# A change to a kernel

A Trainium2 kernel in raw Bass. Each change is traced through the code before it is run; then its result is given, and at the end why.

## The inputs

From the reference program:

~~~python
kernel_name = 'mk_seq_preln_d1_jaxref_r4_3fe075'
~~~

The reference program's inputs, by name, type and shape:

~~~text
L0_attn_inputs: float32 [16, 512, 256]
L0_attn_W_qkv: float32 [256, 4096]
L0_attn_W_out: float32 [2048, 256]
L0_ffn_U1: float32 [256, 64]
L0_ffn_V1: float32 [64, 1024]
L0_ffn_b1: float32 [1024]
L0_ffn_U2: float32 [1024, 64]
L0_ffn_V2: float32 [64, 256]
L0_ffn_b2: float32 [256]
~~~

## The kernel

This version passes the check below. Parts that the changes do not touch are left out, as marked.

~~~python
from contextlib import ExitStack
import concourse.bass as bass
from concourse import mybir
F32 = mybir.dt.float32
F16 = mybir.dt.float16
BF16 = mybir.dt.bfloat16
ALU = mybir.AluOpType
ACT = mybir.ActivationFunctionType
P = 128
D = 256
DC = D // P
S = 512
T = S // P
HD = 64
KV = 16
QD = 2 * KV * HD
KD = KV * HD
FF = 1024
FC = FF // P
RANK = 64
RING = 8
SEG = 5
AUG = 10
AUG0, MAX0 = 64, 96
ATT = 7
EPS = 1e-5
W_SCALE, WO_SCALE, FFN_SCALE = 16.0, 32.0, 8.0
Q_OUT = 1.0 / (W_SCALE * 8.0)
KV_OUT = 1.0 / W_SCALE
SCORE_BLOCKS = [[(0, 0, 0, 512)], [(1, 0, 0, 512)],
                [(0, 1, 0, 384), (0, 3, 384, 128)], [(1, 1, 0, 384), (1, 3, 384, 128)],
                [(0, 2, 0, 256), (1, 2, 256, 256)]]
P_AT = {(h, kt): (n, off) for n, blocks in enumerate(SCORE_BLOCKS) for h, kt, off, _ in blocks}
MAX_BLOCKS = [[(0, 3, 0)], [(0, 2, 0), (0, 0, 384)], [(0, 1, 0), (1, 1, 256)],
              [(1, 3, 0)], [(1, 2, 0), (1, 0, 384)]]
K_DMAS, Q_DMAS = 6, 4
MAX_SEG, K_SEG, V_SEG, O_SEG = 2, 0, 4, 4
OUT_RING, OUT_GROUP, OUT_LAG, OUT_SEG = 8, 4, 12, 4
X_LOAD = 1
# ... lines 40 to 44 left out
LN2_AT = {(9 + t, 2): t for t in range(T)}
LN2_T_AT = {(9 + t, 3): t for t in range(T)}
U1_AT = {(9 + t, 4): t for t in range(T)}
H_PAIRS = {(13, 1): 0, (15, 1): 1, (1, 1): 2, (3, 1): 3}
SPLIT_PAIRS = {(13, 2): 0, (15, 2): 1, (1, 2): 2, (3, 2): 3}
U2_PAIRS = {(14, 3): 0, (0, 3): 1, (2, 3): 2, (4, 3): 3}
QF_AT, Y_AT, STORE_AT = (5, 0), (5, 3), 5
X_PAIRS = {(15, 3): 0, (15, 4): 1}
def before(s, n, lag):
    return divmod(SEG * s + n - lag, SEG)
def q_segment(s):
    return 2 if s % 2 else 1
def q_lag(s):
    return 1
def k_lag(s):
    return 1
def v_lag(s):
    return 1 if s >= 8 else 0
SKIP_BANK = (6, 7)
# ... lines 64 to 92 left out
BANKS = 3
PROJ = {use: k % BANKS for k, use in enumerate(projection_order())}
MULTIPLES = (1, 2, 4, 8, 16, 32, 64, 80, 128, 192)
FREE = 1
FIRST, MID, LAST, TAIL = "first", "mid", "last", "tail"
def steps(mode):
    return range(STORE_AT + 1) if mode == TAIL else range(KV)
class Count:
    def __init__(self, i, regs=None, times=1, plus=0):
        self.i, self.regs, self.times, self.plus = i, regs, times, plus
    def __add__(self, n):
        return Count(self.i, self.regs, self.times, self.plus + n)
    __radd__ = __add__
    def __sub__(self, n):
        return self + -n
    def __mul__(self, n):
        return Count(self.i, self.regs, self.times * n, self.plus * n)
    __rmul__ = __mul__
    def __gt__(self, n):
        return bool(self.regs) or self.value() > n
    def value(self):
        return self.i * self.times + self.plus
def out_use(s):
    return (s - OUT_LAG) % KV // OUT_GROUP, (s - OUT_LAG) % KV % OUT_GROUP
def out_before(i, s):
    kv = s - ATT - 1
    return 16 * i + (kv - OUT_RING) // OUT_GROUP * OUT_GROUP + OUT_GROUP
def out_in(mode, s):
    return mode in (FIRST, MID) if s >= OUT_LAG else mode in (MID, LAST)
def in_stage(mode, s, lag):
    return s >= lag if mode == FIRST else s < lag if mode == LAST else mode == MID
def layer(nc, x, w_qkv, w_out, u1, v1, b1, u2, v2, b2, k_aug, q_aug, ident_d, ident_b_d, causal_d, out):
    B = x.shape[0]
    ctx = ExitStack()
    with ctx:
        def sb(name, shape, dt):
            return ctx.enter_context(nc.sbuf_tensor(name, shape, dt))
        def psum(name):
            return ctx.enter_context(nc.psum_tensor(name, [P, 512], F32))
        def sem(name):
            return ctx.enter_context(nc.semaphore(name))
        wqkv = [sb(f"wqkv_{p}", [P, DC, QD + 2 * KD], F16) for p in ("hi", "lo")]
        wo = [sb(f"wo_{p}", [P, KV, D], F16) for p in ("hi", "lo")]
# ... lines 136 to 159 left out
        ot = sb("o_t", [P, OUT_RING, 2, S], F16)
# ... lines 161 to 166 left out
        bst = sb("bn_stats", [P, T, 6], F32)
        agg = sb("bn_aggr", [P, T, 2], F32)
# ... lines 169 to 171 left out
        xacc = sb("x_acc", [P, T, D], F32)
        x2 = sb("x2_rows", [P, T, D], F32)
        bst2 = sb("bn_stats2", [P, T, 6], F32)
        agg2 = sb("bn_aggr2", [P, T, 2], F32)
        veps2 = sb("var_eps2", [P, T], F32)
# ... lines 177 to 179 left out
        h_f = sb("h_f32", [P, 2, S], F32)
        q_sum = sb("ffn_q_sum", [P, S], F32)
# ... lines 182 to 185 left out
        score_bank = [psum("scores0"), psum("scores1")]
        max_bank = [psum("max_scores0"), psum("max_scores1")]
        o_bank = psum("o_acc")
        proj_bank = [psum(f"proj{b}") for b in range(BANKS)]
# ... lines 190 to 192 left out
        xres_in, y_out = [sem(f"xres_in{t}") for t in range(T)], sem("y_out")
# ... lines 194 to 197 left out
        ot_in = [sem("ot_in0"), sem("ot_in1")]
        pe_scores, pe_max, pe_av, pe_m = sem("pe_scores"), sem("pe_max"), sem("pe_av"), sem("pe_m")
        pe_ln1, pe_ln2, pe_q, pe_k, pe_v = sem("pe_ln1"), sem("pe_ln2"), sem("pe_q"), sem("pe_k"), sem("pe_v")
        pe_op, pe_pp, pe_h, pe_u2, pe_y = sem("pe_op"), sem("pe_pp"), sem("pe_h"), sem("pe_u2"), sem("pe_y")
        hi_q, hi_k, hi_v, hi_o, hi_m = sem("hi_q"), sem("hi_k"), sem("hi_v"), sem("hi_o"), sem("hi_m")
        hi_ln1, hi_ln2, hi_pp, hi_qf = sem("hi_ln1"), sem("hi_ln2"), sem("hi_pp"), sem("hi_qf")
        exp_done, hi_p, lo_p = sem("exp_done"), sem("hi_p"), sem("lo_p")
        gelu_done, hi_h, lo_h = sem("gelu_done"), sem("hi_h"), sem("lo_h")
        u_acc = sem("ffn_q_sum_done")
        max_done, lo_q, lo_k, lo_v, lo_o, lo_m = sem("max_done"), sem("lo_q"), sem("lo_k"), sem("lo_v"), sem("lo_o"), sem("lo_m")
# ... lines 208 to 211 left out
        acc_done, st2, ag2, ve2, rs2, x2n_done = sem("acc_done"), sem("ln2_stats"), sem("ln2_aggr"), sem("ln2_veps"), sem("ln2_rstd"), sem("ln2_done")
        gate = sem("gate")
        block = ctx.enter_context(nc.Block())
        def at(count):
            if not isinstance(count, Count):
                return count
            if not count.regs:
                return count.value()
            if not count.plus:
                return count.regs[count.times]
            count.regs["eng"].reg_add(count.regs["target"], count.regs[count.times], count.plus)
            return count.regs["target"]
        def max_place(s, n):
            return max_bank[(SEG * s + n) % 2], 2
        def iterations(name, eng, body):
            body(Count(0), FIRST)
            for i in range(1, B):
                body(Count(i), MID)
            body(Count(B), LAST)
            body(Count(B + 1), TAIL)
        def ffn_batch(i, s):
            return i - 1 if s >= 8 else i - 2
        def ffn_in(i, s):
            return 0 <= ffn_batch(i, s).value() < B
        def x_src(b):
            return x[b].rearrange("(t p) d -> p t d", p=P)
        @block.sync
        def _(sp):
            sp.sem_inc(y_out, FREE)
            stage = [qa, qb]
            sp.dma_start(xt[:, :, :], x_src(0)).then_inc(x_in, 16)
# ... lines 243 to 324 left out
        def _(pe):
# ... lines 326 to 329 left out
            def mm(out_ap, lhs, rhs, start, stop):
                return nc.tensor.matmul(out_ap, lhs, rhs, start=start, stop=stop, skip_group_check=True)
            def split_mm(out_ap, lhs, rhs, first=True, last=True):
                mm(out_ap, lhs[1], rhs[0], first, False)
                mm(out_ap, lhs[0], rhs[1], False, False)
                return mm(out_ap, lhs[0], rhs[0], False, last)
            pe.wait_ge(ident_in, 16)
            def transpose_x(b, pair):
                bank = proj_bank[PROJ["x", pair]]
                if pair == 0:
                    pe.wait_ge(xn_done, at(T * (b + 1)))
                for c in range(DC):
                    for t in range(2):
                        col = (c * 2 + t) * P
                        last = nc.tensor.transpose(bank[:, col:col + P], xt[:, 2 * pair + t, c * P:(c + 1) * P], ident[:, :])
                last.then_inc(pe_ln1, 1)
# ... lines 346 to 349 left out
            def body(i, mode):
                def next_proj(use, semaphore, count):
                    b = PROJ[use]
                    if b in proj_free:
                        read, times = proj_free[b]
                        pe.wait_ge(read, at(times))
                    proj_free[b] = (semaphore, count)
                    return proj_bank[b]
                def scores(s, n):
                    a = i * KV + s - ATT
                    r = (s - ATT) % RING
                    if n == 0:
                        if (s - ATT) % 4 == 0:
                            q4 = (s - ATT) // 4
                            pe.wait_ge(m_in[q4 % 2], at(32 * (2 * i + q4 // 2 + 1)))
                    if SEG * a + n - 1 > 0:
                        pe.wait_ge(exp_done, at(SEG * a + n - 1))
                    bank = score_bank[(SEG * s + n) % 2]
                    for h, kt, off, width in SCORE_BLOCKS[n]:
                        keys = slice(kt * P, (kt + 1) * P)
                        o = bank[:, off:off + width]
                        mm(o, ka[:, r, keys], qa[:, r, h, kt * P:S], True, False)
                        mm(o[:, 0:P], causal[:, S - P:S], ident_b[:, :], False, False)
                        last = mm(o, kb[:, r, keys], qb[:, r, h, kt * P:S], False, True)
                    last.then_inc(pe_scores, 1)
# ... lines 375 to 391 left out
                def transpose_max(s):
                    gr = i * 4 + (s - 6) // 4
                    bank = next_proj(("max", s), lo_m, gr + 1)
                    pe.wait_ge(max_done, at(4 * SEG * (gr + 1)))
                    nc.tensor.transpose(bank[0:8 * T, 0:P], mcol[:, (s - 6) // 4 % 2, :, :].rearrange("p c t -> p (c t)"),
                                        ident[:, :]).then_inc(pe_m, 1)
# ... lines 398 to 416 left out
                def project(bank, col, semaphore):
                    for c in range(DC):
                        last = split_mm(bank[:, :], [w[:, c, col:col + P] for w in wqkv],
                                        [v[:, c, :] for v in xnt], c == 0, c == DC - 1)
                    last.then_inc(semaphore, 1)
                def project_v(s):
                    t, half = s % 8, s // 8
                    bank = next_proj(("v", s), lo_v, i * 8 + half * 4 + t + 1)
                    col = QD + KD + half * 512
                    for c in range(DC):
                        last = split_mm(bank[:, :], [v[:, c, t * P:(t + 1) * P] for v in xnt],
                                        [w[:, c, col:col + 512] for w in wqkv], c == 0, c == DC - 1)
                    last.then_inc(pe_v, 1)
                def project_out(s):
                    group, t = out_use(s)
                    bank = next_proj(("out", s), acc_done, 16 * i + s - OUT_LAG + 1)
                    if t == 0:
                        for slot in range(2):
                            pe.wait_ge(ot_in[slot], at(16 * (8 * i + (s - OUT_LAG) // 2 + 2)))
                    for k in range(OUT_GROUP):
                        kv = OUT_GROUP * group + k
                        last = split_mm(bank[:, 0:D], [ot[:, kv % OUT_RING, part, t * P:(t + 1) * P] for part in range(2)],
                                        [w[:, kv, :] for w in wo], k == 0, k == OUT_GROUP - 1)
                    last.then_inc(pe_op, 1)
                def transpose_x2(t):
                    u = (i - 1) * 4 + t
                    bank = next_proj(("ln2", t), lo_ln2, u + 1)
                    pe.wait_ge(x2n_done, at(u + 1))
                    for c in range(DC):
                        last = nc.tensor.transpose(bank[:, c * P:(c + 1) * P], x2n[:, c * P:(c + 1) * P], ident[:, :])
                    last.then_inc(pe_ln2, 1)
                def ffn_p(t):
                    u = (i - 1) * 4 + t
                    bank = next_proj(("p", t), lo_pp, u + 1)
                    pe.wait_ge(lo_ln2, at(u + 1))
                    for c in range(DC):
                        last = split_mm(bank[0:RANK, 0:P], [w[:, c, :] for w in u1s],
                                        [v[:, c, :] for v in x2nt], c == 0, c == DC - 1)
                    last.then_inc(pe_pp, 1)
                def ffn_h(f, pair):
                    for c in (2 * pair, 2 * pair + 1):
                        bank = next_proj(("h", c), gelu_done, f * FC + c + 1)
                        if c == 0:
                            pe.wait_ge(lo_pp, at(4 * (f + 1)))
                        mm(bank[:, :], v1s[1][:, c * P:(c + 1) * P], pp[:, :], True, False)
                        mm(bank[:, :], v1s[0][:, c * P:(c + 1) * P], pp[:, :], False, True).then_inc(pe_h, 1)
                def ffn_u2(f, pair):
                    bank = next_proj(("u", pair), u_acc, f * 4 + pair + 1)
                    for c in (2 * pair, 2 * pair + 1):
                        pe.wait_ge(hi_h, at(f * FC + c + 1))
                        mm(bank[:, :], u2s[:, c, :], h_hi[:, c % 2, :], c % 2 == 0, False)
                        pe.wait_ge(lo_h, at(f * FC + c + 1 + FREE))
                        mm(bank[:, :], u2s[:, c, :], h_lo[:, c % 2, :], False, c % 2 == 1).then_inc(pe_u2, 1)
                def ffn_y(f, pair):
                    bank = next_proj(("y", pair), y_done, 2 * f + pair + 1 + FREE)
                    if pair == 0:
                        pe.wait_ge(lo_qf, at(f + 1 + FREE))
                    for t in range(2):
                        tok = slice((2 * pair + t) * P, (2 * pair + t + 1) * P)
                        last = split_mm(bank[:, t * D:(t + 1) * D], [qf_hi[:, tok], qf_lo[:, tok]],
                                        [v[:, :] for v in v2s])
                    last.then_inc(pe_y, 1)
                for s in steps(mode):
                    if mode == FIRST and s == 2:
# ... lines 481 to 483 left out
                        pe.wait_ge(const_in, 64)
                    if mode == FIRST and s == 8:
                        pe.wait_ge(set_done, 1)
                    for n in range(SEG):
                        if in_stage(mode, s, ATT):
                            scores(s, n)
                        if (s, n) in H_PAIRS and ffn_in(i, s):
                            ffn_h(ffn_batch(i, s), H_PAIRS[s, n])
                        if n == MAX_SEG and s % 4 == 2 and in_stage(mode, s, 6):
                            transpose_max(s)
                        if in_stage(mode, s, 2):
                            max_scores(s, n)
                        if (s, n) in X_PAIRS and mode in (FIRST, MID):
                            pair = X_PAIRS[s, n]
                            next_proj(("x", pair), lo_ln1, 2 * (i + 1) + pair + 1)
                            transpose_x(i + 1, pair)
                        if n == K_SEG and s % 2 == 1 and mode in (FIRST, MID):
                            pair = (s - 1) // 2
                            project(next_proj(("k", s), lo_k, i * (KV // 2) + pair + 1), QD + pair * P, pe_k)
                        if n == OUT_SEG and out_in(mode, s):
                            project_out(s)
                        if n == q_segment(s) and mode in (FIRST, MID):
                            if s == 0:
                                pe.wait_ge(lo_ln1, at(2 * (i + 1)))
                            project(next_proj(("q", s), lo_q, i * KV + s + 1), s * P, pe_q)
                        if n in (1, 3) and in_stage(mode, s, ATT + 1):
# ... lines 510 to 513 left out
                            project_v(s)
                        if (s, n) in U1_AT and mode != FIRST:
                            ffn_p(U1_AT[s, n])
                        if (s, n) == Y_AT and ffn_in(i, s):
                            ffn_y(ffn_batch(i, s), 0)
                            ffn_y(ffn_batch(i, s), 1)
                        if (s, n) in U2_PAIRS and ffn_in(i, s):
                            ffn_u2(ffn_batch(i, s), U2_PAIRS[s, n])
            iterations("pe", pe, body)
        @block.scalar
        def _(act):
            def copy(out_ap, in_ap, scale=1.0):
                return nc.scalar.activation(out_ap, in_ap, ACT.Copy, scale=scale)
            for c, stage in enumerate((qa, qb)):
# ... lines 528 to 530 left out
            def high_x(b, pair):
                act.wait_ge(pe_ln1, at(2 * b + pair + 1))
                copy(xnt[0][:, :, pair * 256:(pair + 1) * 256],
                     proj_bank[PROJ["x", pair]][:, :].rearrange("p (c q) -> p c q", c=DC)).then_inc(hi_ln1, 1)
            high_x(0, 0)
            high_x(0, 1)
            act.wait_ge(w_in[2], 32)
            for half in range(2):
                last = copy(wo[0][:, half * KV // 2:(half + 1) * KV // 2, :], staged_wo[half], WO_SCALE)
            last.then_inc(split_hi, 1)
            act.wait_ge(w_in[3], 96)
            small = p_hi[:, :, :, :].rearrange("p a b c -> p (a b c)").bitcast(F32)
# ... lines 543 to 548 left out
            def body(i, mode):
                def proj(*use):
                    return proj_bank[PROJ[use]]
                def exponentiate(s, n):
                    count = SEG * (i * KV + s - ATT) + n
                    act.wait_ge(pe_scores, at(count + 1))
                    back = 2 if s == 0 and n < 2 else 3
                    if count - back + 1 > 0:
                        act.wait_ge(lo_p, at(count - back + 1))
                    k = SEG * s + n
                    nc.scalar.activation(p_f[:, k % 3, :], score_bank[k % 2][:, :], ACT.Exp).then_inc(exp_done, 1)
                def high_p(s, n):
                    a = i * KV + s - ATT
                    act.wait_ge(exp_done, at(SEG * a + n + 1))
                    if n == 0:
                        if 2 * (a - 1) > 0:
                            act.wait_ge(pe_av, at(2 * (a - 1)))
                    k = (SEG * s + n) % (SEG * KV)
                    copy(p_hi[:, s % 2, n, :], p_f[:, k % 3, :]).then_inc(hi_p, 1)
                def high_k(s):
                    act.wait_ge(pe_k, at(i * (KV // 2) + (s + 1) // 2))
                    landed = K_DMAS * 16 * (2 * i + (s - 3) // RING + 1)
                    if landed > 0:
                        act.wait_ge(kdup_in[(s - 3) % RING // 2], at(landed))
                    copy(ks[0][:, :], proj("k", s)[:, :], KV_OUT).then_inc(hi_k, 1)
                def high_q(s):
                    g = i * KV + s
                    act.wait_ge(pe_q, at(g + 1))
                    landed = Q_DMAS * 16 * (2 * i + (s - 2) // RING + 1)
                    if landed > 0:
                        act.wait_ge(qdup_in[(s - 2) % RING], at(landed))
                    copy(qs[0][:, s % 2, :], proj("q", s)[:, :], Q_OUT).then_inc(hi_q, 1)
                for s in steps(mode):
# ... lines 582 to 584 left out
                    for n in range(SEG):
# ... lines 586 to 627 left out
                        if mode != FIRST:
                            if (s, n) in LN2_T_AT:
                                u = (i - 1) * 4 + LN2_T_AT[s, n]
                                act.wait_ge(pe_ln2, at(u + 1 + FREE))
                                act.wait_ge(pe_pp, at(u + FREE))
                                copy(x2nt[0][:, :, :], proj("ln2", LN2_T_AT[s, n])[:, 0:D].rearrange("p (c q) -> p c q", c=DC)).then_inc(hi_ln2, 1)
                        if ffn_in(i, s):
                            f = ffn_batch(i, s)
                            if (s, n) in H_PAIRS:
                                for c in (2 * H_PAIRS[s, n], 2 * H_PAIRS[s, n] + 1):
                                    act.wait_ge(pe_h, at(f * FC + c + 1 + FREE))
                                    act.wait_ge(lo_h, at(f * FC + max(c - 1, 0) + FREE))
                                    nc.scalar.activation(h_f[:, c % 2, :], proj("h", c)[:, :], ACT.Gelu_apprx_tanh,
                                                         bias=b1c[:, c:c + 1], scale=1.0 / FFN_SCALE).then_inc(gelu_done, 1)
                            if (s, n) == QF_AT:
                                act.wait_ge(u_acc, at((f + 1) * 4))
                                copy(qf_hi, q_sum[:, :], 1.0 / FFN_SCALE).then_inc(hi_qf, 1)
                        if n == V_SEG and s % 8 < 4 and mode in (FIRST, MID):
                            t, half = s % 8, s // 8
                            act.wait_ge(pe_v, at(i * 8 + half * 4 + t + 1))
                            if 2 * (i * KV + (0 if half else -8)) > 0:
                                act.wait_ge(pe_av, at(2 * (i * KV + (0 if half else -8))))
                            copy(v_hi[:, t, half * 8:(half + 1) * 8, 0:HD],
                                 proj("v", s)[:, :].rearrange("p (k d) -> p k d", d=HD), KV_OUT).then_inc(hi_v, 1)
                        if (s, n) in U1_AT and mode != FIRST:
                            t = U1_AT[s, n]
                            act.wait_ge(pe_pp, at((i - 1) * 4 + t + 1 + FREE))
                            if t == 0:
                                act.wait_ge(pe_h, at((i - 1) * FC + FREE))
                            copy(pp[0:RANK, t * P:(t + 1) * P], proj("p", t)[0:RANK, 0:P], 1.0 / FFN_SCALE).then_inc(hi_pp, 1)
            iterations("act", act, body)
        @block.vector
        def _(dve):
            def low(out_ap, bank, high, scale):
                return nc.vector.scalar_tensor_tensor(out=out_ap, in0=bank, scalar=scale, in1=high,
                                                      op0=ALU.mult, op1=ALU.subtract)
# ... lines 664 to 703 left out
            def low_x(b, pair):
                dve.wait_ge(hi_ln1, at(2 * b + pair + 1))
                cols = slice(pair * 256, (pair + 1) * 256)
                low(xnt[1][:, :, cols], proj_bank[PROJ["x", pair]][:, :].rearrange("p (c q) -> p c q", c=DC),
                    xnt[0][:, :, cols], 1.0).then_inc(lo_ln1, 1)
# ... lines 709 to 711 left out
            def body(i, mode):
                def proj(*use):
                    return proj_bank[PROJ[use]]
                def maxima(s, n):
# ... lines 716 to 721 left out
                    for h, qt, off in MAX_BLOCKS[n]:
                        bank = max_place(s, n)[0][:, off:off + (qt + 1) * P]
                        col = 2 * ((s - 2) % 4) + h
                        last = nc.vector.tensor_tensor_reduce(
                            out=bank, in0=bank, in1=causal[:, (T - 1 - qt) * P:S], scale=1.0, scalar=-3e38,
                            op0=ALU.add, op1=ALU.max, accum_out=mcol[:, (s - 2) // 4 % 2, col, qt:qt + 1])
                    last.then_inc(max_done, 1)
                def add_out(to, s, of):
                    t = out_use(s)[1]
                    nc.vector.scalar_tensor_tensor(out=to[:, t, :], in0=proj("out", s)[:, 0:D], scalar=1.0 / WO_SCALE,
                                                   in1=of[:, t, :], op0=ALU.mult, op1=ALU.add).then_inc(acc_done, 1)
                def normalise(s, h):
                    a = i * KV + s - ATT - 1
                    dve.wait_ge(pe_av, at(2 * a + h + 1))
                    o = o_bank[:, 0:T * (HD + 1)].rearrange("p (t c) -> p t c", t=T)
                    nc.vector.reciprocal(rden[:, h, :], o[:, :, HD]).then_inc(recip_done, 1)
                    if h == 0:
                        if a > 1:
                            dve.wait_ge(lo_o, at(a - 1))
                    dve.wait_ge(recip_done, at(2 * a + h + 1))
                    nc.vector.tensor_tensor(o_f[:, (s - ATT - 1) % 2, :, h * HD:(h + 1) * HD], o[:, :, 0:HD],
                                            rden[:, h, :].unsqueeze(2).to_broadcast([P, T, HD]),
                                            ALU.mult).then_inc(o_done, 1)
                for s in steps(mode):
                    g = i * KV + s
                    for n in range(SEG):
# ... lines 748 to 768 left out
                        if n == K_SEG + k_lag(s) and s % 2 == 1 and mode in (FIRST, MID):
                            dve.wait_ge(hi_k, at(i * (KV // 2) + (s + 1) // 2))
                            low(ks[1][:, :], proj("k", s)[:, :], ks[0][:, :], KV_OUT).then_inc(lo_k, 1)
                        if n == q_segment(s) + q_lag(s) and mode in (FIRST, MID):
                            dve.wait_ge(hi_q, at(g + 1))
                            low(qs[1][:, s % 2, :], proj("q", s)[:, :], qs[0][:, s % 2, :], Q_OUT).then_inc(lo_q, 1)
                        if (s, n) in X_PAIRS and mode in (FIRST, MID):
                            low_x(i + 1, X_PAIRS[s, n])
                        if n == OUT_SEG and out_in(mode, s):
                            group, t = out_use(s)
                            dve.wait_ge(pe_op, at(16 * i + s - OUT_LAG + 1))
                            if group == 0:
                                dve.wait_ge(xres_in[t], at(16 * (i + 1)))
                                add_out(xacc, s, xacc)
                            elif group < KV // OUT_GROUP - 1:
                                add_out(xacc, s, xacc)
                            else:
                                if t == 0:
                                    dve.wait_ge(y_out, at(16 * (i - 1) + FREE))
                                add_out(x2, s, xacc)
                        if mode != FIRST:
                            if n == OUT_SEG and s in range(OUT_LAG - T, OUT_LAG):
                                t = out_use(s)[1]
                                u = (i - 1) * 4 + t
                                dve.wait_ge(acc_done, at(16 * i + s - OUT_LAG + 1))
                                nc.vector.bn_stats(bst2[:, t, :], x2[:, t, :]).then_inc(st2, 1)
                                dve.wait_ge(st2, at(u + 1))
                                dve.sem_inc(gate, 1)
                                nc.vector.bn_aggr(agg2[:, t, :], bst2[:, t, :]).then_inc(ag2, 1)
                                dve.wait_ge(ag2, at(u + 1))
                                nc.vector.tensor_scalar(veps2[:, t:t + 1], agg2[:, t, 1:2], EPS, None, ALU.add).then_inc(ve2, 1)
                            if (s, n) in LN2_T_AT:
                                u = (i - 1) * 4 + LN2_T_AT[s, n]
                                dve.wait_ge(hi_ln2, at(u + 1))
                                low(x2nt[1][:, :, :], proj("ln2", LN2_T_AT[s, n])[:, 0:D].rearrange("p (c q) -> p c q", c=DC),
                                    x2nt[0][:, :, :], 1.0).then_inc(lo_ln2, 1)
                        if ffn_in(i, s):
                            f = ffn_batch(i, s)
                            if (s, n) in SPLIT_PAIRS:
                                pair = SPLIT_PAIRS[s, n]
                                for c in (2 * pair, 2 * pair + 1):
                                    dve.wait_ge(gelu_done, at(f * FC + c + 1))
                                    if c >= 2:
                                        dve.wait_ge(pe_u2, at(f * FC + c - 1))
                                    elif c == 0:
                                        dve.wait_ge(pe_y, at(2 * f + FREE))
                                    nc.vector.tensor_copy(h_hi[:, c % 2, :], h_f[:, c % 2, :]).then_inc(hi_h, 1)
                            if (s, n) == QF_AT:
                                dve.wait_ge(hi_qf, at(f + 1))
                                low(qf_lo, q_sum[:, :], qf_hi, 1.0 / FFN_SCALE).then_inc(lo_qf, 1)
                            if (s, n) == Y_AT:
                                for pair in range(2):
                                    dve.wait_ge(pe_y, at(2 * f + pair + 1 + FREE))
                                    if pair == 0:
                                        dve.wait_ge(b2_done, at(4 * (f + 1)))
                                    rows = x2[:, 2 * pair:2 * pair + 2, :]
                                    nc.vector.scalar_tensor_tensor(out=rows, in0=proj("y", pair)[:, :].rearrange("p (t d) -> p t d", d=D),
                                                                   scalar=1.0 / FFN_SCALE, in1=rows, op0=ALU.mult,
                                                                   op1=ALU.add).then_inc(y_done, 1)
                        if n in (1, 3) and in_stage(mode, s, ATT + 1):
                            normalise(s, n // 2)
                        if (s, n) in U2_PAIRS and ffn_in(i, s):
                            f, pair = ffn_batch(i, s), U2_PAIRS[s, n]
                            dve.wait_ge(pe_u2, at(f * FC + 2 * pair + 2))
                            if pair == 0:
                                dve.wait_ge(lo_qf, at(f + FREE))
                                nc.vector.tensor_copy(q_sum[:, :], proj("u", 0)[:, :]).then_inc(u_acc, 1)
                            else:
                                dve.wait_ge(u_acc, at(f * 4 + pair))
                                nc.vector.tensor_tensor(q_sum[:, :], proj("u", pair)[:, :], q_sum[:, :],
                                                        ALU.add).then_inc(u_acc, 1)
                        if mode in (FIRST, MID):
                            if (s, n) in ST1_AT:
                                t = ST1_AT[s, n]
                                if t == 0:
                                    dve.wait_ge(x_in, at(16 * (i + 2)))
                                nc.vector.bn_stats(bst[:, t, :], xt[:, t, :]).then_inc(st1, 1)
                            if (s, n) in AG1_AT:
                                t = AG1_AT[s, n]
                                dve.wait_ge(st1, at(T * (i + 1) + t + 1))
                                dve.sem_inc(gate, 1)
                                nc.vector.bn_aggr(agg[:, t, :], bst[:, t, :]).then_inc(ag1, 1)
                            if (s, n) == VE1_AT:
                                dve.wait_ge(ag1, at(T * (i + 2)))
                                nc.vector.tensor_scalar(veps[:, :], agg[:, :, 1], EPS, None, ALU.add).then_inc(ve1, 1)
                            if (s, n) == NMR1_AT:
                                dve.wait_ge(rs1, at(i + 2))
# ... lines 856 to 866 left out
        def _(pool):
            pool.sem_inc(lo_h, FREE)
            pool.wait_ge(split_done, 1)
            def power1(b):
                pool.wait_ge(ve1, at(b + 1))
                nc.gpsimd.tensor_tensor(rstd[:, :], veps[:, :], nhalf[:, :], ALU.pow).then_inc(rs1, 1)
            power1(0)
            pool.wait_ge(rs1, 1)
            nc.gpsimd.memset(kb[HD:P, :, :].bitcast(F32), 0.0).then_inc(k_rows, 1)
            pool.wait_ge(k_rows, 1)
            nc.gpsimd.memset(kb[MAX0:MAX0 + 2, :, :], 1.0).then_inc(k_rows, 1)
            pool.wait_ge(k_rows, 2)
            pool.wait_ge(split_done, 3)
            nc.gpsimd.memset(qb[HD:P, :, :, :].bitcast(F32), 0.0).then_inc(zeroed, 1)
            pool.wait_ge(zeroed, 1)
            def body(i, mode):
                def low_p(count, slot, n, k):
                    pool.wait_ge(hi_p, at(count + 1))
                    nc.gpsimd.tensor_tensor(p_lo[:, slot, n, :], p_f[:, k % 3, :], p_hi[:, slot, n, :],
                                            ALU.subtract).then_inc(lo_p, 1)
                for s in steps(mode):
                    for n in range(SEG):
                        if n > 0 and in_stage(mode, s, ATT):
                            low_p(SEG * (i * KV + s - ATT) + n - 1, s % 2, n - 1, SEG * s + n - 1)
                        if n == 0 and in_stage(mode, s, ATT + 1):
                            low_p(SEG * (i * KV + s - ATT) - 1, (s - 1) % 2, SEG - 1, (SEG * s - 1) % (SEG * KV))
                        if n == 0 and in_stage(mode, s, ATT + 2):
                            slot = (s - ATT - 2) % 2
                            pool.wait_ge(hi_o, at(i * KV + s - ATT - 1))
                            nc.gpsimd.tensor_tensor(o_hl[:, slot, 1, :], o_f[:, slot, :, :].rearrange("p t c -> p (t c)"),
                                                    o_hl[:, slot, 0, :], ALU.subtract).then_inc(lo_o, 1)
                        if (s, n) == RS1_AT and mode in (FIRST, MID):
                            power1(i + 1)
                        if mode != FIRST:
                            if (s, n) in RSTD2_AT:
                                t = RSTD2_AT[s, n]
                                pool.wait_ge(ve2, at((i - 1) * 4 + t + 1))
                                nc.gpsimd.tensor_tensor(rstd2[:, t:t + 1], veps2[:, t:t + 1], nhalf[:, 0:1],
                                                        ALU.pow).then_inc(rs2, 1)
                            if before(s, n, 1) in LN2_AT:
                                t = LN2_AT[before(s, n, 1)]
                                pool.wait_ge(x2n_done, at((i - 1) * 4 + t + 1))
                                nc.gpsimd.tensor_tensor(x2[:, t, :], x2[:, t, :], b2b[:, :], ALU.add).then_inc(b2_done, 1)
                        if (s, n) in SPLIT_PAIRS and ffn_in(i, s):
                            f, pair = ffn_batch(i, s), SPLIT_PAIRS[s, n]
                            for c in (2 * pair, 2 * pair + 1):
                                    pool.wait_ge(hi_h, at(f * FC + c + 1))
                                    nc.gpsimd.tensor_tensor(h_lo[:, c % 2, :], h_f[:, c % 2, :], h_hi[:, c % 2, :],
                                                            ALU.subtract).then_inc(lo_h, 1)
            pool.wait_ge(const_in, 64)
            iterations("pool", pool, body)
_NAMES = ["L0_attn_inputs", "L0_attn_W_qkv", "L0_attn_W_out", "L0_ffn_U1", "L0_ffn_V1", "L0_ffn_b1",
# ... lines 919 to 929 left out
        part = sk.astype(np.float16).astype(np.float64)
# ... lines 931 to 944 left out
def kernel(**inputs):
# ... lines 946 to 954 left out
    for name, a in [(n, inputs[n]) for n in _NAMES] + list(consts.items()):
# ... lines 956 to 959 left out
        args.append(nc.dram_tensor(f"in_{name}", a.shape, _mybir.dt.from_np(a.dtype), kind="ExternalInput").ap())
    out = nc.dram_tensor("out_0", inputs["L0_attn_inputs"].shape, F32, kind="ExternalOutput").ap()
# ... lines 962 to 965 left out
~~~

## The check

Each version is built for the chip and then run in the instruction-level simulator with its race detector on. The run must end, and the outputs must be finite and agree with the reference within bounds. A version can fail by a data race, a semaphore race, a deadlock, NaN or inf, wrong values, a read of memory that it has not written, or a refusal by the build. The simulator fills memory that was never written with NaN and refuses most reads of bytes that still belong to an earlier tile. The race detector takes semaphore waits and drains, with what follows from them, as order. Queue order serves between TensorE's matmuls and transposes, except in the row-tile case below; on another engine it does not order a compute instruction's write after an earlier compute instruction's read, whatever the distance. It also counts as data races, when nothing orders them, two engines on one PSUM bank and 32-partition quadrant, reads included; two matmuls from different row tiles of one tiling mode into one bank and quadrant; and two Pool instructions in which different Q7 cores both read or both write the same 16 partitions, the cores being counted from each operand's start partition. A wait on an engine's compute instruction covers its earlier compute instructions. Most reads of SBUF or PSUM bytes last written under another tensor's name are refused, padding included.

## Change 1, to the kernel above

~~~diff
--- before.py
+++ after.py
@@ -48,6 +48,9 @@
 H_PAIRS = {(13, 1): 0, (15, 1): 1, (1, 1): 2, (3, 1): 3}
 SPLIT_PAIRS = {(13, 2): 0, (15, 2): 1, (1, 2): 2, (3, 2): 3}
 U2_PAIRS = {(14, 3): 0, (0, 3): 1, (2, 3): 2, (4, 3): 3}
+END_H_PAIRS = {(13, 1): 0, (14, 1): 1, (15, 1): 2, (0, 1): 3}
+END_SPLIT_PAIRS = {(13, 2): 0, (14, 2): 1, (15, 2): 2, (0, 2): 3}
+END_U2_PAIRS = {(14, 3): 0, (15, 3): 1, (0, 3): 2, (1, 3): 3}
 QF_AT, Y_AT, STORE_AT = (5, 0), (5, 3), 5
 X_PAIRS = {(15, 3): 0, (15, 4): 1}
 def before(s, n, lag):
@@ -233,6 +236,22 @@
             return i - 1 if s >= 8 else i - 2
         def ffn_in(i, s):
             return 0 <= ffn_batch(i, s).value() < B
+        def at_end(f):
+            return f.value() == B - 1
+        def h_pairs(i, s):
+            return {} if not ffn_in(i, s) else END_H_PAIRS if at_end(ffn_batch(i, s)) else H_PAIRS
+        def split_pairs(i, s):
+            return {} if not ffn_in(i, s) else END_SPLIT_PAIRS if at_end(ffn_batch(i, s)) else SPLIT_PAIRS
+        def u2_pairs(i, s):
+            return {} if not ffn_in(i, s) else END_U2_PAIRS if at_end(ffn_batch(i, s)) else U2_PAIRS
+        def h_place(f, c):
+            return max_bank[c % 2] if at_end(f) else proj_bank[PROJ["h", c]]
+        def u_place(f, pair):
+            return score_bank[pair % 2] if at_end(f) else proj_bank[PROJ["u", pair]]
+        def out_place(mode, s):
+            if mode == LAST and s >= OUT_LAG - T:
+                return (max_bank + score_bank)[out_use(s)[1]]
+            return proj_bank[PROJ["out", s]]
         def x_src(b):
             return x[b].rearrange("(t p) d -> p t d", p=P)
         @block.sync
@@ -438,6 +457,21 @@
                         last = split_mm(bank[:, 0:D], [ot[:, kv % OUT_RING, part, t * P:(t + 1) * P] for part in range(2)],
                                         [w[:, kv, :] for w in wo], k == 0, k == OUT_GROUP - 1)
                     last.then_inc(pe_op, 1)
+                def project_out_end():
+                    pe.wait_ge(max_done, SEG * KV * B)
+                    pe.wait_ge(exp_done, SEG * KV * B)
+                    pe.wait_ge(ot_in[0], 16 * 8 * B)
+                    pe.wait_ge(ot_in[1], 16 * (8 * B - 1))
+                    for k in range(OUT_GROUP):
+                        kv = KV - OUT_GROUP + k
+                        if k == OUT_GROUP - 1:
+                            pe.wait_ge(ot_in[1], 16 * 8 * B)
+                        for t in range(T):
+                            last = split_mm(out_place(LAST, OUT_LAG - T + t)[:, 0:D],
+                                            [ot[:, kv % OUT_RING, part, t * P:(t + 1) * P] for part in range(2)],
+                                            [w[:, kv, :] for w in wo], k == 0, k == OUT_GROUP - 1)
+                            if k == OUT_GROUP - 1:
+                                last.then_inc(pe_op, 1)
                 def transpose_x2(t):
                     u = (i - 1) * 4 + t
                     bank = next_proj(("ln2", t), lo_ln2, u + 1)
@@ -455,13 +489,27 @@
                     last.then_inc(pe_pp, 1)
                 def ffn_h(f, pair):
                     for c in (2 * pair, 2 * pair + 1):
-                        bank = next_proj(("h", c), gelu_done, f * FC + c + 1)
+                        if at_end(f):
+                            bank = h_place(f, c)
+                            if c < 2:
+                                pe.wait_ge(acc_done, at(16 * (f + 1)))
+                            else:
+                                pe.wait_ge(gelu_done, at(f * FC + c - 1))
+                        else:
+                            bank = next_proj(("h", c), gelu_done, f * FC + c + 1)
                         if c == 0:
                             pe.wait_ge(lo_pp, at(4 * (f + 1)))
                         mm(bank[:, :], v1s[1][:, c * P:(c + 1) * P], pp[:, :], True, False)
                         mm(bank[:, :], v1s[0][:, c * P:(c + 1) * P], pp[:, :], False, True).then_inc(pe_h, 1)
                 def ffn_u2(f, pair):
-                    bank = next_proj(("u", pair), u_acc, f * 4 + pair + 1)
+                    if at_end(f):
+                        bank = u_place(f, pair)
+                        if pair < 2:
+                            pe.wait_ge(acc_done, at(16 * (f + 1)))
+                        else:
+                            pe.wait_ge(u_acc, at(f * 4 + pair - 1))
+                    else:
+                        bank = next_proj(("u", pair), u_acc, f * 4 + pair + 1)
                     for c in (2 * pair, 2 * pair + 1):
                         pe.wait_ge(hi_h, at(f * FC + c + 1))
                         mm(bank[:, :], u2s[:, c, :], h_hi[:, c % 2, :], c % 2 == 0, False)
@@ -487,8 +535,8 @@
                     for n in range(SEG):
                         if in_stage(mode, s, ATT):
                             scores(s, n)
-                        if (s, n) in H_PAIRS and ffn_in(i, s):
-                            ffn_h(ffn_batch(i, s), H_PAIRS[s, n])
+                        if (s, n) in h_pairs(i, s):
+                            ffn_h(ffn_batch(i, s), h_pairs(i, s)[s, n])
                         if n == MAX_SEG and s % 4 == 2 and in_stage(mode, s, 6):
                             transpose_max(s)
                         if in_stage(mode, s, 2):
@@ -500,7 +548,9 @@
                         if n == K_SEG and s % 2 == 1 and mode in (FIRST, MID):
                             pair = (s - 1) // 2
                             project(next_proj(("k", s), lo_k, i * (KV // 2) + pair + 1), QD + pair * P, pe_k)
-                        if n == OUT_SEG and out_in(mode, s):
+                        if n == OUT_SEG and mode == LAST and s == OUT_LAG - T:
+                            project_out_end()
+                        elif n == OUT_SEG and out_in(mode, s) and not (mode == LAST and s > OUT_LAG - T):
                             project_out(s)
                         if n == q_segment(s) and mode in (FIRST, MID):
                             if s == 0:
@@ -517,8 +567,8 @@
                         if (s, n) == Y_AT and ffn_in(i, s):
                             ffn_y(ffn_batch(i, s), 0)
                             ffn_y(ffn_batch(i, s), 1)
-                        if (s, n) in U2_PAIRS and ffn_in(i, s):
-                            ffn_u2(ffn_batch(i, s), U2_PAIRS[s, n])
+                        if (s, n) in u2_pairs(i, s):
+                            ffn_u2(ffn_batch(i, s), u2_pairs(i, s)[s, n])
             iterations("pe", pe, body)
         @block.scalar
         def _(act):
@@ -633,11 +683,12 @@
                                 copy(x2nt[0][:, :, :], proj("ln2", LN2_T_AT[s, n])[:, 0:D].rearrange("p (c q) -> p c q", c=DC)).then_inc(hi_ln2, 1)
                         if ffn_in(i, s):
                             f = ffn_batch(i, s)
-                            if (s, n) in H_PAIRS:
-                                for c in (2 * H_PAIRS[s, n], 2 * H_PAIRS[s, n] + 1):
+                            if (s, n) in h_pairs(i, s):
+                                pair = h_pairs(i, s)[s, n]
+                                for c in (2 * pair, 2 * pair + 1):
                                     act.wait_ge(pe_h, at(f * FC + c + 1 + FREE))
                                     act.wait_ge(lo_h, at(f * FC + max(c - 1, 0) + FREE))
-                                    nc.scalar.activation(h_f[:, c % 2, :], proj("h", c)[:, :], ACT.Gelu_apprx_tanh,
+                                    nc.scalar.activation(h_f[:, c % 2, :], h_place(f, c)[:, :], ACT.Gelu_apprx_tanh,
                                                          bias=b1c[:, c:c + 1], scale=1.0 / FFN_SCALE).then_inc(gelu_done, 1)
                             if (s, n) == QF_AT:
                                 act.wait_ge(u_acc, at((f + 1) * 4))
@@ -728,8 +779,30 @@
                     last.then_inc(max_done, 1)
                 def add_out(to, s, of):
                     t = out_use(s)[1]
-                    nc.vector.scalar_tensor_tensor(out=to[:, t, :], in0=proj("out", s)[:, 0:D], scalar=1.0 / WO_SCALE,
+                    nc.vector.scalar_tensor_tensor(out=to[:, t, :], in0=out_place(mode, s)[:, 0:D], scalar=1.0 / WO_SCALE,
                                                    in1=of[:, t, :], op0=ALU.mult, op1=ALU.add).then_inc(acc_done, 1)
+                def residual(s):
+                    group, t = out_use(s)
+                    dve.wait_ge(pe_op, at(16 * i + s - OUT_LAG + 1))
+                    if group == 0:
+                        dve.wait_ge(xres_in[t], at(16 * (i + 1)))
+                        add_out(xacc, s, xacc)
+                    elif group < KV // OUT_GROUP - 1:
+                        add_out(xacc, s, xacc)
+                    else:
+                        if t == 0:
+                            dve.wait_ge(y_out, at(16 * (i - 1) + FREE))
+                        add_out(x2, s, xacc)
+                def statistics(s):
+                    t = out_use(s)[1]
+                    u = (i - 1) * 4 + t
+                    dve.wait_ge(acc_done, at(16 * i + s - OUT_LAG + 1))
+                    nc.vector.bn_stats(bst2[:, t, :], x2[:, t, :]).then_inc(st2, 1)
+                    dve.wait_ge(st2, at(u + 1))
+                    dve.sem_inc(gate, 1)
+                    nc.vector.bn_aggr(agg2[:, t, :], bst2[:, t, :]).then_inc(ag2, 1)
+                    dve.wait_ge(ag2, at(u + 1))
+                    nc.vector.tensor_scalar(veps2[:, t:t + 1], agg2[:, t, 1:2], EPS, None, ALU.add).then_inc(ve2, 1)
                 def normalise(s, h):
                     a = i * KV + s - ATT - 1
                     dve.wait_ge(pe_av, at(2 * a + h + 1))
@@ -775,28 +848,18 @@
                         if (s, n) in X_PAIRS and mode in (FIRST, MID):
                             low_x(i + 1, X_PAIRS[s, n])
                         if n == OUT_SEG and out_in(mode, s):
-                            group, t = out_use(s)
-                            dve.wait_ge(pe_op, at(16 * i + s - OUT_LAG + 1))
-                            if group == 0:
-                                dve.wait_ge(xres_in[t], at(16 * (i + 1)))
-                                add_out(xacc, s, xacc)
-                            elif group < KV // OUT_GROUP - 1:
-                                add_out(xacc, s, xacc)
+                            if mode == LAST and s >= OUT_LAG - T:
+                                if s == OUT_LAG - T:
+                                    dve.wait_ge(acc_done, at(16 * i - T))
+                                    for k in range(T):
+                                        residual(s + k)
+                                    for k in range(T):
+                                        statistics(s + k)
                             else:
-                                if t == 0:
-                                    dve.wait_ge(y_out, at(16 * (i - 1) + FREE))
-                                add_out(x2, s, xacc)
+                                residual(s)
+                                if s in range(OUT_LAG - T, OUT_LAG) and mode != FIRST:
+                                    statistics(s)
                         if mode != FIRST:
-                            if n == OUT_SEG and s in range(OUT_LAG - T, OUT_LAG):
-                                t = out_use(s)[1]
-                                u = (i - 1) * 4 + t
-                                dve.wait_ge(acc_done, at(16 * i + s - OUT_LAG + 1))
-                                nc.vector.bn_stats(bst2[:, t, :], x2[:, t, :]).then_inc(st2, 1)
-                                dve.wait_ge(st2, at(u + 1))
-                                dve.sem_inc(gate, 1)
-                                nc.vector.bn_aggr(agg2[:, t, :], bst2[:, t, :]).then_inc(ag2, 1)
-                                dve.wait_ge(ag2, at(u + 1))
-                                nc.vector.tensor_scalar(veps2[:, t:t + 1], agg2[:, t, 1:2], EPS, None, ALU.add).then_inc(ve2, 1)
                             if (s, n) in LN2_T_AT:
                                 u = (i - 1) * 4 + LN2_T_AT[s, n]
                                 dve.wait_ge(hi_ln2, at(u + 1))
@@ -804,8 +867,8 @@
                                     x2nt[0][:, :, :], 1.0).then_inc(lo_ln2, 1)
                         if ffn_in(i, s):
                             f = ffn_batch(i, s)
-                            if (s, n) in SPLIT_PAIRS:
-                                pair = SPLIT_PAIRS[s, n]
+                            if (s, n) in split_pairs(i, s):
+                                pair = split_pairs(i, s)[s, n]
                                 for c in (2 * pair, 2 * pair + 1):
                                     dve.wait_ge(gelu_done, at(f * FC + c + 1))
                                     if c >= 2:
@@ -827,15 +890,15 @@
                                                                    op1=ALU.add).then_inc(y_done, 1)
                         if n in (1, 3) and in_stage(mode, s, ATT + 1):
                             normalise(s, n // 2)
-                        if (s, n) in U2_PAIRS and ffn_in(i, s):
-                            f, pair = ffn_batch(i, s), U2_PAIRS[s, n]
+                        if (s, n) in u2_pairs(i, s):
+                            f, pair = ffn_batch(i, s), u2_pairs(i, s)[s, n]
                             dve.wait_ge(pe_u2, at(f * FC + 2 * pair + 2))
                             if pair == 0:
                                 dve.wait_ge(lo_qf, at(f + FREE))
-                                nc.vector.tensor_copy(q_sum[:, :], proj("u", 0)[:, :]).then_inc(u_acc, 1)
+                                nc.vector.tensor_copy(q_sum[:, :], u_place(f, 0)[:, :]).then_inc(u_acc, 1)
                             else:
                                 dve.wait_ge(u_acc, at(f * 4 + pair))
-                                nc.vector.tensor_tensor(q_sum[:, :], proj("u", pair)[:, :], q_sum[:, :],
+                                nc.vector.tensor_tensor(q_sum[:, :], u_place(f, pair)[:, :], q_sum[:, :],
                                                         ALU.add).then_inc(u_acc, 1)
                         if mode in (FIRST, MID):
                             if (s, n) in ST1_AT:
@@ -907,8 +970,8 @@
                                 t = LN2_AT[before(s, n, 1)]
                                 pool.wait_ge(x2n_done, at((i - 1) * 4 + t + 1))
                                 nc.gpsimd.tensor_tensor(x2[:, t, :], x2[:, t, :], b2b[:, :], ALU.add).then_inc(b2_done, 1)
-                        if (s, n) in SPLIT_PAIRS and ffn_in(i, s):
-                            f, pair = ffn_batch(i, s), SPLIT_PAIRS[s, n]
+                        if (s, n) in split_pairs(i, s):
+                            f, pair = ffn_batch(i, s), split_pairs(i, s)[s, n]
                             for c in (2 * pair, 2 * pair + 1):
                                     pool.wait_ge(hi_h, at(f * FC + c + 1))
                                     nc.gpsimd.tensor_tensor(h_lo[:, c % 2, :], h_f[:, c % 2, :], h_hi[:, c % 2, :],
~~~

### Trace

1. Hunks in order.
   - Constants: `END_H_PAIRS`, `END_SPLIT_PAIRS`, `END_U2_PAIRS` give the last batch a denser FFN schedule.
   - Helpers: `at_end`, three pair selectors, and `h_place`, `u_place`, `out_place`, which map h to `max_bank`, u to `score_bank`, and out group 3 of LAST to all four.
   - PE: `project_out_end` with waits on `max_done`, `exp_done` and `ot_in`. `ffn_h` and `ffn_u2` get an end branch. The dispatch sites change.
   - ACT: gelu takes its pair and its bank from the helpers.
   - DVE: `add_out` uses `out_place`. `residual` and `statistics` are factored out and batched at (8,4) of LAST. Split and u2 accumulation use the helpers.
   - Pool: the `h_lo` split uses the helper.

2. Which iterations change? `ffn_batch` gives i-1 for s>=8 and i-2 otherwise. LAST (i=B) with s>=8 gives B-1, and TAIL (i=B+1) with s<8 gives B-1. LAST with s<8 gives B-2, so it keeps the old tables. The end tables use (13..15) in LAST and (0..1) in TAIL, and `steps(TAIL)` covers 0..5. Each of the four pairs appears once on each engine. `Count` arithmetic without regs makes every `at` a plain integer.

3. `project_out_end` runs at LAST (8,4). `out_use(8)` has (8-12)%16 = 12, giving group 3, t 0; s=9..11 give t 1..3. Places are max0, max1, score0, score1. Could maxima or exp still be using them? Per batch there are 80 of each. `pe.wait_ge(max_done, SEG * KV * B)` and the same on `exp_done` need 80B. The passing code's own counts agree: `transpose_max` at gr=4B-1 waits 4*5*4B = 80B, and `scores` counts SEG*a+n. The last score step is LAST s=6 and the last max step is s=1. A wait on an engine's compute instruction covers its earlier compute instructions, so both engines are finished with those banks.

4. `ot_in`: the old wait at s=8 was 16*(8B + (-4)//2 + 2) = 128B on each slot. The new one takes 128B on slot 0 (kv 12, 14), 16(8B-1) on slot 1 (kv 13), then 128B on slot 1 before k=3 (kv 15). Could increments from kv 15's DMA meet the 16(8B-1) wait while kv 13 is in flight? The Trainium skill's DMA page warns of exactly this for two DMAs sharing a semaphore. The source `o_hl` has slots alternating with kv, and kv 15 rewrites kv 13's slot. Pool's printed wait before that rewrite is `hi_o`, so ACT's write must be the one that follows kv 13's transfer. That ACT line and the DMA issue are left out. Without such an order the passing version would already overwrite a DMA's source. The risk stays small but is not closed by a printed line.

5. PE accumulation: for k=0..3, t=0..3 are written to four different banks, with start at k=0 in each. The PSUM page's zero region is one bank, so interleaving groups clears nothing of another. `pe_op` rises from 16B-4 to 16B in t order, and `residual(s+k)` waits 16B-3, -2, -1, 16B. DVE reads max0 only after its final matmul, while PE may be writing max1 or the score banks: different banks.

6. DVE batch at (8,4): `dve.wait_ge(acc_done, at(16 * i - T))` needs 16B-4, which is what groups 0..2 of batch B-1 and everything earlier give; so `xacc` is complete before being read. t=0 waits `y_out` at 16(B-1)+1, covering the stores of all earlier batches, and the later rows follow on the same queue. Then `statistics` waits `acc_done` 16B-3..16B before each `bn_stats`. `bst2`, `agg2` and `veps2` rows 1..3 are now overwritten sooner. Do readers of batch B-2 still use them? The `y_out` wait follows that batch's Y, which follows its h, its p and its LN2 and thus its rstd reads. Closed by that wait. Counts u+1 on `st2`, `ag2`, `ve2` keep their order, and MID still runs statistics at s=8..11.

7. Does DVE blocking at (8,4) make a cycle? PE at (8,4) needs kv 15's output, whose normalise is DVE (7,x)... by a=i*16+s-8, kv 15 is s=7 in LAST, before (8,4). Pool's `lo_o` is at (8,0). The former code needed the same 128B at this point. No cycle.

8. h in max banks. c=0 and 1 wait `acc_done` 16B, after DVE's last read of these banks. c=2 waits gelu_done 8f+1, c=3 8f+2, c=4 8f+3, and so on: the reader of the same parity bank two chunks before. ACT reads chunk c after `pe_h` 8f+c+1+FREE. While PE writes parity 1, ACT may read parity 0: different banks.

9. u in score banks. Pairs 0 and 1 wait `acc_done` 16B. Pair 2 waits u_acc 4f+1 (pair 0 read), pair 3 waits 4f+2. Correct reader each time. DVE's own `u_acc` waits 4f+pair order `q_sum`.

10. SBUF reuse with H1 now ahead of U0. `h_f[0]` is rewritten by gelu c=2 after lo_h 8f+1+FREE, meaning Pool has finished chunk 0, which itself followed `hi_h`. `h_hi[0]` for c=2 waits pe_u2 8f+1; its increment sits on the `h_lo` matmul. Pool writes `h_lo[0]` for c=2 after hi_h 8f+3, which follows that wait. Parity 1 is the same one higher.

11. Deadlock by hand. PE (13,1) H0; (14,1) H1 needs gelu 0, 1; (14,3) U0 needs hi and lo of 0, 1, produced at (13,2). DVE (14,2) waits pe_u2 8f+1 and 8f+2 from PE (14,3), which needs nothing DVE issues later. PE (15,1) H2 needs gelu 2, 3; ACT's gelu 2 and 3 need lo of 0, 1. PE (15,3) U1 needs hi/lo 2, 3 from (14,2). DVE (15,2) waits pe_u2 8f+3, 8f+4 from (15,3). TAIL: H3 needs gelu 4, 5, whose lo waits are 2, 3; U2 pair 2 at (0,3) needs hi/lo 4, 5 from (15,2) and u_acc 4f+1 from DVE (14,3). DVE (0,2) waits for chunks 4, 5 of that. PE (1,3) needs hi/lo 6, 7 and u_acc 4f+2 from (15,3). QF at (5,0) then sees 4(f+1). No cycle.

12. Skipped `next_proj` entries: the last-batch group-3 out, h and u uses no longer write proj banks, and so do not record. Later ln2, p and y uses wait on the last actual recorded reader. A recorded chain with fewer members remains complete. `pp` is written before (13,1) and guarded by lo_pp 4(f+1).

13. Operands: PE writes fp32 PSUM; ACT and DVE read one PSUM tensor each; Pool touches none. Each width is at most one bank. Every read bank is written first under the same tensor name.

14. Weighing: no printed line gives a fault. The riskiest new access is the group-3 projection into banks formerly held by maxima and exp, closed by `pe.wait_ge(max_done, SEG * KV * B)` and its `exp_done` twin. The residual doubt is the partial `ot_in[1]` wait. The forecast is a pass.

Verdict before the run: it passes the check (chance of passing: 90 in 100).

### Result

The version passed the check. It also gave the right result on a Trainium2 chip.

## Why change 1 passed

A near version failed with a data race:

~~~text
RaceCondition: Single-core race (core 0)
READ(x_acc) without proper synchronization with prior op WRITE(x_acc) which is DVE instruction #6752, but this READ is only synchronized with DVE instructions through #6751.
Prior Instruction I-61953 : DVE TensorScalarPtr wait:S[pe_op]>=252 out=[dt.float32@x_acc_set+768:[[1024, 128], [1, 256]]] in=[dt.float32@proj0_set:[[512, 128], [1, 256]], 0.03125, dt.float32@x_acc_set+768:[[1024, 128], [1, 256]]] op0=AluOpType.mult reverse0=False op1=AluOpType.add reverse1=False apply_transpose=False is_tensor_scalar_addr=False is_scalar_tensor_tensor=True is_tensor_tensor_scan=False negate_second_output=False  update:S[acc_done]++1
[cut]
~~~

From that version to this one:

~~~diff
--- before.py
+++ after.py
@@ -851,4 +851,5 @@
                             if mode == LAST and s >= OUT_LAG - T:
                                 if s == OUT_LAG - T:
+                                    dve.wait_ge(acc_done, at(16 * i - T))
                                     for k in range(T):
                                         residual(s + k)
~~~

The easiest break is in `x_acc`. The last-batch branch runs four `residual` calls before any `statistics` call. Each `add_out(x2, s, xacc)` reads a row that a group-2 `add_out(xacc, s, xacc)` wrote on the same engine.

In the starting kernel, the s=8 statistics wait, `dve.wait_ge(acc_done, at(16 * i + s - OUT_LAG + 1))`, came before the adds of rows 1 to 3. Batching moves that wait behind all four adds. In addition, `project_out_end` waits on `max_done`, `exp_done` and `ot_in`, none of which names the last group-2 add, that of row 3 at s=7, so `pe_op` does not carry its completion.

The near version's message shows this. The prior write waits `pe_op>=252` at offset 768, which is row 3. With 16B-4=252, B is 16 and the step is s=7 of LAST. The read is ordered only through #6751, one short of #6752. Its instruction is cut from the message; it is likely the row-3 add of `residual(11)`.

The added `dve.wait_ge(acc_done, at(16 * i - T))` waits for 252, the count that very write brings. The deciding rule is the checker's: waits and drains count as order. The Vector page also says that DRAIN does not make a same-engine read-after-write safe.

The trace in hindsight. The forecast was right. Step 6 decided it: it quotes the `acc_done` wait, recounts it as 16B-4 and says `xacc` is complete before being read. Step 14 ranked the group-3 projection banks as the riskiest access, while the near version's run puts the fault on `x_acc`, which step 6 had closed. Steps 4 and 7 leaned on left-out lines for the output transfer and its wait. The pass settles for the checker the doubt about `ot_in[1]` at 16(8B-1), and the bank reuse. The chip run gave a right result, which is one run and no proof of order.

To carry over. When per-row work on one engine is regrouped so that all adds precede all statistics, list the waits that sat between the adds and check that a completion wait still covers each same-engine read of an earlier write.
